# A change to a kernel

A Trainium2 kernel in raw Bass. Each change is traced through the code before it is run; then its result is given, and at the end why.

## The inputs

From the reference program:

~~~python
kernel_name = 'mk_prb_d1_jaxref_r4_b1caac'
_drawn_inputs = setup_inputs
def setup_inputs(seed: int=0):
    np.random.seed(seed)
    _w = jnp.asarray
    def _L0_attn_setup():
        import jax, jax.numpy as jnp
        import numpy as np
        H = 16
        G = 16
        R = 4
        WIN = 64
        NEG = -1000000000.0
        key = jax.random.key(seed)
        ks = jax.random.split(key, 9)
        dm, D = (256, 256 // H)
        s = 0.02
        return {'x': jax.random.normal(ks[0], (1, 512, dm), dtype=jnp.float32), 'Wq': jax.random.normal(ks[1], (dm, dm), dtype=jnp.float32) * s, 'Wk': jax.random.normal(ks[2], (dm, dm), dtype=jnp.float32) * s, 'Wv': jax.random.normal(ks[3], (dm, dm), dtype=jnp.float32) * s, 'Wo': jax.random.normal(ks[4], (dm, dm), dtype=jnp.float32) * s, 'Wck': jax.random.normal(ks[5], (G * D, D), dtype=jnp.float32) * s, 'Wcv': jax.random.normal(ks[6], (G * D, D), dtype=jnp.float32) * s, 'Wg': jax.random.normal(ks[7], (D, 3), dtype=jnp.float32) * s, 'bg': jnp.zeros((3,), dtype=jnp.float32)}
    _L0_attn_in = _L0_attn_setup()
    def _L0_ffn_setup():
        import jax, jax.numpy as jnp
        import numpy as np
        E = 8
        K = 2
        CAP_FACTOR = 1.0
        key = jax.random.key(seed)
        k0, k1, k2, k3 = jax.random.split(key, 4)
        B, S, M, H = (4, 512, 256, 1024)
        x = jax.random.normal(k0, (B, S, M), jnp.float32)
        wg = jax.random.normal(k1, (M, E), jnp.float32) * 0.02
        w1 = jax.random.normal(k2, (E, M, H), jnp.float32) * 0.02
        b1 = jnp.zeros((E, H), jnp.float32)
        w2 = jax.random.normal(k3, (E, H, M), jnp.float32) * 0.02
        b2 = jnp.zeros((E, M), jnp.float32)
        return {'x': x, 'wg': wg, 'w1': w1, 'b1': b1, 'w2': w2, 'b2': b2}
    _L0_ffn_in = _L0_ffn_setup()
    _d = {'L0_attn_x': _L0_attn_in['x'], 'L0_attn_Wq': _L0_attn_in['Wq'], 'L0_attn_Wk': _L0_attn_in['Wk'], 'L0_attn_Wv': _L0_attn_in['Wv'], 'L0_attn_Wo': _L0_attn_in['Wo'], 'L0_attn_Wck': _L0_attn_in['Wck'], 'L0_attn_Wcv': _L0_attn_in['Wcv'], 'L0_attn_Wg': _L0_attn_in['Wg'], 'L0_attn_bg': _L0_attn_in['bg'], 'L0_ffn_wg': _L0_ffn_in['wg'], 'L0_ffn_w1': _L0_ffn_in['w1'], 'L0_ffn_b1': _L0_ffn_in['b1'], 'L0_ffn_w2': _L0_ffn_in['w2'], 'L0_ffn_b2': _L0_ffn_in['b2']}
    _x0 = _d['L0_attn_x']
    _d['L0_attn_x'] = jax.random.normal(jax.random.fold_in(jax.random.key(seed), 1), (4, 2048, 256), dtype=_x0.dtype)
    del _x0
    return _d
def setup_inputs(seed=0):
    import zlib
    import numpy as np
    out = dict(_drawn_inputs(seed))
    spreads = {'L0_attn_bg': (0.0, 0.8), 'L0_ffn_b1': (0.0, 0.8), 'L0_ffn_b2': (0.0, 0.53)}
    factors = {'L0_attn_Wq': 8.0,
     'L0_attn_Wk': 8.0,
     'L0_attn_Wv': 6.656,
     'L0_attn_Wo': 6.631,
     'L0_attn_Wck': 8.0,
     'L0_attn_Wcv': 8.0,
     'L0_attn_Wg': 8.0,
     'L0_ffn_w1': 3.087}
    for name, (base, spread) in spreads.items():
        noise = np.random.default_rng([zlib.crc32(name.encode()), seed]).standard_normal(out[name].shape)
        drawn = base * np.exp(spread * noise) if base else spread * noise
        out[name] = jnp.asarray(drawn.astype(out[name].dtype))
    for name, factor in factors.items():
        out[name] = (out[name] * factor).astype(out[name].dtype)
    return out
~~~

## The kernel

This version passes the check below. Parts that the changes do not touch are left out, as marked.

~~~python
from contextlib import ExitStack
import concourse.bass as bass
from concourse import mybir
F32 = mybir.dt.float32
BF16 = mybir.dt.bfloat16
I32 = mybir.dt.int32
U32 = mybir.dt.uint32
ALU = mybir.AluOpType
ACT = mybir.ActivationFunctionType
AX = mybir.AxisListType
P = 128
B, T, DM = 4, 2048, 256
H, D = 16, 16
G = 16
NB = T // G
NT = T // P
CH = 512
# ... lines 18 to 53 left out
def step_plan(c, nxt, first=False):
# ... lines 55 to 61 left out
    ahead = ahead_of(nxt) if nxt is not None else []
    cost = {"scores": 430, "values": 900}
    room = sum(cost[b[0]] for b in base) - TAIL
    need, t = [], START
    for n_, (kind, r, kk) in enumerate(ahead):
# ... lines 67 to 71 left out
    for item in base:
        while done < len(ahead) and (need[done - RING] * scale if done >= RING else done * FIRST) <= pe:
            order.append(("ring",) + ahead[done])
# ... lines 75 to 78 left out
    order += [("ring",) + a for a in ahead[done:]]
# ... lines 80 to 91 left out
CONSUMER = {"scs": "A", "loc": "D", "S": "D", "maskT": "A", "out": "D"}
class Ring:
    def __init__(self):
        self.unit, self.freed, self.owners = 0, {"A": 0, "D": 0}, []
    def next(self, kind):
        before = self.owners[-RING] if len(self.owners) >= RING else None
        u = self.unit
        self.unit += 1
        self.freed[CONSUMER[kind]] += 1
        self.owners.append((CONSUMER[kind], self.freed[CONSUMER[kind]]))
# ... lines 102 to 109 left out
def ring_at_body():
    r = Ring()
    for kind, _, _ in PRO:
        r.next(kind)
    r.through([0])
    r.owners = [("D", r.freed["D"] - 1), ("A", r.freed["A"]), ("D", r.freed["D"])]
    return r
def ring_per_body():
    a, b = ring_at_body(), ring_at_body().through(range(1, 2 * NC + 1))
    return b.unit - a.unit, b.freed["A"] - a.freed["A"], b.freed["D"] - a.freed["D"]
RU, RA, RD = ring_per_body()
assert RU % RING == 0
UNITS_H = sum(units_of(c) for c in range(NC))
GROUPS_H = sum(c + 2 for c in range(NC))
def unit_before(ls):
    return sum(units_of(chunk_of(x)) for x in range(ls))
# ... lines 126 to 128 left out
def group_before(ls):
    return sum(chunk_of(x) + 2 for x in range(ls))
def land(eng, sem):
    eng.sem_inc(sem, 1)
def phase_a(nc, d, big):
    with ExitStack() as ctx:
        def sb(name, shape, dt=F32):
            return ctx.enter_context(nc.sbuf_tensor(name, shape, dt))
        def sem(name):
            return ctx.enter_context(nc.semaphore(name))
        bank = [ctx.enter_context(nc.psum_tensor(f"a_bank{i}", [P, CH], F32)) for i in range(8)]
        ident = sb("a_ident", [P, P])
        W = {n: sb(f"a_w{n}", [P, 2, DM]) for n in "qkv"}
        WCK = sb("a_wck", [P, G, P])
        WCV = sb("a_wcv", [P, G, P])
        WG = sb("a_wgate", [P, 3])
        WR = sb("a_wrouter", [P, 2, E])
        eps = sb("a_eps", [P, 1])
        xin = [sb(f"a_xin{i}", [P, 4, DM]) for i in range(2)]
        xn = [sb(f"a_xn{i}", [P, 4, DM]) for i in range(2)]
        xnT = [sb(f"a_xnT{i}", [P, 2, CH]) for i in range(2)]
        st = sb("a_st", [P, 4, 6])
        mv = sb("a_mv", [P, 4, 2])
        std = sb("a_std", [P, 4])
        rstd = sb("a_rstd", [P, 4])
        qT = sb("a_qT", [P, 2, CH])
        kT = sb("a_kT", [P, 2, T])
        vT = sb("a_vT", [P, 2, T])
        part = {n: [sb(f"a_{n}part{i}", [P, 3, 2, CH], BF16) for i in range(2)] for n in "qk"}
        rest = {n: sb(f"a_{n}rest", [P, 2, CH]) for n in "qk"}
        cpart = sb("a_cpart", [P, 3, 2, NB], BF16)
        crest = sb("a_crest", [P, 2, NB])
        vcT = sb("a_vcT", [P, 2, NB])
        const_in = sem("a_const_in")
        zeroed = sem("a_zeroed")
        x_in = [sem(f"a_x_in{i}") for i in range(2)]
        xn_out = [sem(f"a_xn_out{i}") for i in range(2)]
        part_out = [sem(f"a_part_out{i}") for i in range(2)]
        cpart_out = sem("a_cpart_out")
        stats1 = sem("a_stats1")
        stats = sem("a_stats")
        std_ok = sem("a_std_ok")
        rstd_ok = sem("a_rstd_ok")
        xn_ok = sem("a_xn_ok")
        ring_full = sem("a_ring_full")
        freed = {"A": sem("a_freed_act"), "D": sem("a_freed_dve")}
        proj = sem("a_proj")
        first_ok = sem("a_first_ok")
        rest_ok = sem("a_rest_ok")
        vT_ok = sem("a_vT_ok")
        second_ok = sem("a_second_ok")
# ... lines 180 to 195 stand in the diff
                "o (t p) m -> p (o t) m", p=P), xn[cc % 2][:, :, :]).then_inc(xn_out[cc % 2], 16)
        def store_parts(sp, b, cc):
            sp.wait_ge(third_ok, b * 18 + 4 * cc + 5)
            p = cc % 2
            for n, dst in (("q", "qp_d"), ("k", "kp_d")):
                for i in range(3):
                    sp.dma_start(d[dst][i, bass.ds(b * DM, DM), cc * CH:(cc + 1) * CH].rearrange(
                        "(f p) t -> p f t", p=P), part[n][p][:, i, :, :]).then_inc(part_out[p], 16)
        def d_v(b, cc, t2):
# ... lines 205 to 217 stand in the diff
        def _(sp):
            sp.dma_start(ident[:, :], d["ident_f"]).then_inc(const_in, 16)
            for n in "qkv":
                sp.dma_start(W[n][:, :, :], d["W" + n].rearrange("(k p) n -> p k n", p=P)).then_inc(const_in, 16)
            sp.dma_start(WR[:, :, :], d["wg"].rearrange("(k p) n -> p k n", p=P)).then_inc(const_in, 16)
            sp.wait_ge(zeroed, 2)
            for h in range(8):
                rows = slice(D * h, D * h + D)
                sp.dma_start(WG[rows, :], d["Wg"]).then_inc(const_in, 16)
                sp.dma_start(WCK[rows, :, rows], d["Wck"].rearrange("(g d) o -> d g o", d=D)).then_inc(const_in, 16)
                sp.dma_start(WCV[rows, :, rows], d["Wcv"].rearrange("(g d) o -> d g o", d=D)).then_inc(const_in, 16)
            with sp.Fori(0, B) as b:
                for cc in range(4):
                    p = cc % 2
                    sp.wait_ge(xn_ok, b * 4 + cc + 1)
                    sp.dma_start(xin[p][:, :, :], d["x"][bass.ds(b, 1), cc * CH:(cc + 1) * CH, :].rearrange(
                        "o (t p) m -> p (o t) m", p=P)).then_inc(x_in[p], 16)
                    if cc >= 1:
                        store_xn(sp, b, cc - 1)
                    if cc >= 2:
                        store_parts(sp, b, cc - 2)
                store_xn(sp, b, 3)
                store_parts(sp, b, 2)
                store_parts(sp, b, 3)
                sp.wait_ge(third_ok, b * 18 + 19)
                for i in range(3):
                    sp.dma_start(d["kp_d"][i, bass.ds(b * DM, DM), T:TK].rearrange("(f p) t -> p f t", p=P),
                                 cpart[:, i, :, :]).then_inc(cpart_out, 16)
            for p in range(2):
                sp.wait_ge(xn_out[p], 16 + 16 * 2 * B)
                sp.wait_ge(part_out[p], 96 + 96 * 2 * B)
            sp.wait_ge(cpart_out, 48 + 48 * B)
        @blk.gpsimd
        def _(pool):
            for p in range(2):
                pool.sem_inc(xn_out[p], 16)
                pool.sem_inc(part_out[p], 96)
            pool.sem_inc(cpart_out, 48)
            pool.sem_inc(third_ok, 1)
            with pool.Fori(0, B) as b:
                for cc in range(4):
                    p = cc % 2
                    for m, (n, f) in enumerate((n, f) for n in "qk" for f in range(2)):
                        pool.wait_ge(rest_ok, b * 18 + 4 * cc + m + 2)
                        if m == 0:
                            pool.wait_ge(part_out[p], b * 192 + 96 * (cc // 2) + 96)
                        land(pool, landed["P"])
                        pool.tensor_copy(part[n][p][:, 1, f, :], rest[n][:, f, :]).then_inc(second_ok, 1)
                        pool.wait_ge(second_ok, b * 18 + 4 * cc + m + 1)
                        pool.tensor_tensor(part[n][p][:, 2, f, :], rest[n][:, f, :], part[n][p][:, 1, f, :],
                                           ALU.subtract).then_inc(third_ok, 1)
                for f in range(2):
                    pool.wait_ge(rest_ok, b * 18 + 18 + f)
                    if f == 0:
                        pool.wait_ge(cpart_out, b * 48 + 48)
                    land(pool, landed["P"])
                    pool.tensor_copy(cpart[:, 1, f, :], crest[:, f, :]).then_inc(second_ok, 1)
                    pool.wait_ge(second_ok, b * 18 + 17 + f)
                    pool.tensor_tensor(cpart[:, 2, f, :], crest[:, f, :], cpart[:, 1, f, :],
                                       ALU.subtract).then_inc(third_ok, 1)
        @blk.scalar
        def _(act):
# ... lines 280 to 293 stand in the diff
                        if n == "q":
                            act.copy(qT[:, f, :], full[:, :])
                        else:
                            act.copy(kT[:, f, cc * CH:(cc + 1) * CH], full[:, :])
# ... lines 298 to 310 stand in the diff
            dve.memset(WCV[:, :, :], 0.0).then_inc(zeroed, 1)
            dve.memset(eps[:, :], EPS).then_inc(zeroed, 1)
            dve.sem_inc(freed["D"], 2)
            dve.sem_inc(xn_ok, 2)
# ... lines 315 to 342 stand in the diff
                        dve.scalar_tensor_tensor(rest[n][:, f, :], bank[2 + m][:, :], 0.25 if n == "q" else 1.0,
                                                 part[n][p][:, 0, f, :], ALU.mult, ALU.subtract).then_inc(rest_ok, 1)
# ... lines 345 to 386 stand in the diff
                        else:
                            pe.wait_ge(vT_ok, b * 8 + 2 * cc + 1)
                        for k in range(2):
# ... lines 390 to 417 stand in the diff
                        for g in range(G):
# ... lines 419 to 429 stand in the diff
            return ctx.enter_context(nc.sbuf_tensor(name, shape, dt))
        def sem(name):
            return ctx.enter_context(nc.semaphore(name))
        TT = N // P
        pref = [ctx.enter_context(nc.psum_tensor(f"r_pref{k}", [P, TT, E], F32)) for k in range(2)]
        tot = [ctx.enter_context(nc.psum_tensor(f"r_tot{k}", [P, TT, E], F32)) for k in range(2)]
        bgt = sb("r_bg", [P, 3])
        iota8 = sb("r_iota8", [P, E])
        tri = sb("r_tri", [P, P], BF16)
        ones = sb("r_ones", [P, P], BF16)
        onesf = sb("r_onesf", [P, TT])
        tok2 = sb("r_tok2", [P, TT, 2])
        tokid = sb("r_tokid", [P, TT], I32)
        ga = sb("r_ga", [P, TT, 3])
        gm = sb("r_gm", [P, TT])
        top8 = sb("r_top8", [P, TT, 8])
        idx = sb("r_idx", [P, TT, 8], U32)
        idxf = sb("r_idxf", [P, TT, 2])
        ex = sb("r_ex", [P, TT])
        oh = sb("r_oh", [P, 2, TT, E], BF16)
        incl = sb("r_incl", [P, 2, E, TT])
        rank = sb("r_rank", [P, TT, E])
        pos = sb("r_pos", [P, TT, 2])
        ok = sb("r_ok", [P, TT, 2])
# ... lines 454 to 457 left out
        const_in = sem("r_const_in")
        seq = sem("r_seq")
# ... lines 460 to 470 left out
        landed = {e: sem(f"r_landed_{e}") for e in "PDT"}
        blk = ctx.enter_context(nc.Block())
        @blk.sync
        def _(sp):
            sp.dma_start(bgt[:, :], d["bg"].partition_broadcast(P)).then_inc(const_in, 16)
            sp.dma_start(iota8[:, :], d["iota8"]).then_inc(const_in, 16)
            sp.dma_start(tri[:, :], d["tri"]).then_inc(const_in, 16)
            sp.dma_start(tok2[:, :, :], d["tok2"]).then_inc(const_in, 16)
            sp.dma_start(tokid[:, :], d["tokid"]).then_inc(const_in, 16)
# ... lines 480 to 483 left out
        def _(pe):
# ... lines 485 to 490 left out
        def _(act):
# ... lines 492 to 496 left out
        def _(dve):
            n = [0]
            def chain(ins):
                n[0] += 1
                ins.then_inc(seq, 1)
                dve.wait_ge(seq, n[0])
            GL = big["GL"]
# ... lines 504 to 506 left out
            dve.wait_ge(const_in, 80)
            chain(dve.scalar_tensor_tensor(ga[:, :, :], GL[:, :, 0:3], 1.0 / H,
                                           bgt[:, :].unsqueeze(1).to_broadcast([P, TT, 3]), ALU.mult, ALU.add))
            chain(dve.tensor_reduce(gm[:, :], ga[:, :, :], AX.X, ALU.max))
            dve.tensor_tensor(ga[:, :, :], ga[:, :, :], gm[:, :].unsqueeze(2).to_broadcast([P, TT, 3]),
                              ALU.subtract).then_inc(gates_in, 1)
# ... lines 513 to 523 left out
            dve.tensor_tensor(ex[:, :], top8[:, :, 1], top8[:, :, 0], ALU.subtract).then_inc(diff_in, 1)
            dve.wait_ge(gates_exp, 1)
            chain(dve.tensor_reduce(gm[:, :], ga[:, :, :], AX.X, ALU.add))
            chain(dve.reciprocal(gm[:, :], gm[:, :]))
            chain(dve.tensor_tensor(ga[:, :, :], ga[:, :, :], gm[:, :].unsqueeze(2).to_broadcast([P, TT, 3]), ALU.mult))
            chain(dve.memset(ga[0:G, :, :].rearrange("p (b t) g -> p b t g", b=B)[:, :, 0, 0:1], 0.0))
            for b in range(B):
                for j, br in enumerate((1, 0, 2)):
                    i = dve.tensor_copy(big["gates"][:, b * H:(b + 1) * H, :, j],
                                        ga[:, b * NT:(b + 1) * NT, br].unsqueeze(1).to_broadcast([P, H, NT]))
# ... lines 534 to 536 left out
            chain(dve.reciprocal(big["gk"][:, :, 0], gm[:, :]))
            chain(dve.tensor_tensor(big["gk"][:, :, 1], ex[:, :], big["gk"][:, :, 0], ALU.mult))
            dve.wait_ge(counted, 1)
            for k in range(2):
                for e in range(E):
                    i = dve.tensor_tensor_scan(out=incl[:, k, e, :], data0=onesf[:, :], data1=tot[k][:, :, e],
                                               initial=incl[:, 0, e, TT - 1:TT] if k else 0.0,
                                               op0=ALU.mult, op1=ALU.add)
                chain(i)
            for k in range(2):
                chain(dve.tensor_tensor(rank[:, :, :], incl[:, k, :, :].rearrange("p e t -> p t e"), pref[k][:, :, :], ALU.add))
                chain(dve.tensor_tensor(rank[:, :, :], rank[:, :, :], tot[k][:, :, :], ALU.subtract))
                chain(dve.tensor_tensor(rank[:, :, :], rank[:, :, :], oh[:, k, :, :], ALU.mult))
                chain(dve.tensor_reduce(pos[:, :, k], rank[:, :, :], AX.X, ALU.add))
            chain(dve.tensor_scalar(ok[:, :, :], pos[:, :, :], float(CAP), None, ALU.is_lt))
            chain(dve.tensor_tensor(big["gk"][:, :, :], big["gk"][:, :, :], ok[:, :, :], ALU.mult))
            chain(dve.tensor_scalar(pos[:, :, :], pos[:, :, :], float(CAP - 1), None, ALU.min))
            chain(dve.scalar_tensor_tensor(pos[:, :, :], idxf[:, :, :], float(CAP), pos[:, :, :], ALU.mult, ALU.add))
            chain(dve.tensor_copy(big["slot"][:, :, :], pos[:, :, :]))
            chain(dve.tensor_tensor(sc[:, :, :], pos[:, :, :], tok2[:, :, :], ALU.subtract))
            chain(dve.tensor_tensor(sc[:, :, :], sc[:, :, :], ok[:, :, :], ALU.mult))
            chain(dve.tensor_tensor(sc[:, :, :], sc[:, :, :], tok2[:, :, :], ALU.add))
            dve.tensor_copy(big["scat"][:, :, :], sc[:, :, :]).then_inc(slots, 1)
        @blk.gpsimd
        def _(pool):
            pool.wait_ge(slots, 1)
            pool.wait_ge(tab_zero, 16)
            with pool.Fori(0, TT // 8) as i:
                for p in range(2):
                    pool.tensor_copy(si[p][:, :, :], big["scat"][:, bass.ds(i * 8 + 4 * p, 4), :]).then_inc(si_ok, 1)
                    pool.tensor_copy(ti[p][:, :], tokid[:, bass.ds(i * 8 + 4 * p, 4)]).then_inc(si_ok, 1)
# ... lines 568 to 576 left out
def phase_b(nc, d, big):
    with ExitStack() as ctx:
        def sb(name, shape, dt=F32):
            return ctx.enter_context(nc.sbuf_tensor(name, shape, dt))
        def sem(name):
            return ctx.enter_context(nc.semaphore(name))
# ... lines 583 to 588 left out
        V, gates = big["V"], big["gates"]
# ... lines 590 to 610 left out
        ident = sb("b_ident", [P, P], BF16)
# ... lines 612 to 624 left out
        const_in = sem("b_const_in")
# ... lines 626 to 628 left out
        ring_full = sem("b_ring_full")
        freed = {"A": sem("b_freed_act"), "D": sem("b_freed_dve")}
# ... lines 631 to 661 left out
        landed = {e: sem(f"b_landed_{e}") for e in "PDT"}
        blk = ctx.enter_context(nc.Block())
        @blk.sync
        def _(sp):
            for n, t in consts:
                sp.dma_start(t[:], d[n]).then_inc(const_in, 16)
            for p in range(2):
                sp.dma_start(K[p][QK:ROWS, :], d["k_ones"]).then_inc(const_in, 16)
                sp.dma_start(KW[p][QK:ROWS, :], d["kw_ones"]).then_inc(const_in, 16)
            def load(head, p):
                for r, (a, b) in enumerate(((0, 0), (0, 1), (0, 2), (1, 0), (1, 1), (2, 0))):
                    rows = slice(D * r, D * r + D)
                    sp.dma_start(Q[p][rows, :], d["qp_d"][a, bass.ds(head * D, D), :]).then_inc(kq_in[p], 16)
                    sp.dma_start(K[p][rows, :], d["kp_d"][b, bass.ds(head * D, D), :]).then_inc(kq_in[p], 16)
                    sp.dma_start(KW[p][rows, :], d["kp_d"][b, bass.ds(head * D, D), 0:T]).then_inc(kq_in[p], 16)
# ... lines 677 to 686 left out
        def _(pe):
            def form_ring(kind, r, kk, c, p, mpar, u, before, n, first_load=None):
                out = ring[u % RING]
                if before is not None:
                    who, k = before
                    pe.wait_ge(freed[who], (n["ra"] if who == "A" else n["rd"]) + k)
# ... lines 693 to 736 left out
                i.then_inc(ring_full, 1)
# ... lines 738 to 744 left out
            def scores(c, u, slot, at_once, p, par, unit):
                pe.wait_ge(exp_ok, unit + (SLOTS if at_once else 1))
# ... lines 747 to 785 left out
            def step(n, ls, last):
# ... lines 787 to 792 left out
                for it in step_plan(c, nxt, ls == 0):
                    if it[0] == "ring":
                        _, kind, r, kk = it
# ... lines 796 to 820 left out
            pe.wait_ge(const_in, consts_total)
            pe.wait_ge(filled, 1)
            pe.sem_inc(pv_ok, 2)
# ... lines 824 to 840 left out
        def _(act):
            def ring_unit(kind, c, p, par, u, n, step):
                act.wait_ge(ring_full, n["ru"] + u + 1)
                out = ring[u % RING]
                if kind == "scs":
                    act.wait_ge(rep_ok, step + 1)
                    act.copy(scs[par][:, :, 4:4 + 32 * (c + 1)],
                             out[:, :].rearrange("p (t n) -> p t n", t=4)[:, :, 0:32 * (c + 1)]).then_inc(freed["A"], 1)
                else:
                    nb = 32 * (c + 1)
                    act.copy(maskT[par][0:nb, :], out[0:nb, :].bitcast(BF16)[:, 0:CH]).then_inc(freed["A"], 1)
            def max_rows(c, p, step):
                act.wait_ge(maxrow_full, step + 1)
                act.copy(Q[p][QK:ROWS, c * CH:(c + 1) * CH], accB[QK:ROWS, :]).then_inc(maxrow_ok, 1)
            def step(n, ls, last):
# ... lines 856 to 860 left out
                for it in step_plan(c, nxt, ls == 0):
                    if it[0] == "ring":
                        u, _ = rg.next(it[1])
# ... lines 864 to 867 left out
                    elif it[0] == "scores":
# ... lines 869 to 871 left out
                        act.wait_ge(s_full, n["unit"] + u0 + u + 1)
                        if u % 4 == 0:
                            act.wait_ge(pv_ok, n["group"] + g0 + g + 1)
                        at = (u % 4) * CH
                        act.activation(PR[(g0 + g) % 2][:, at:at + w], S[slot_of(ls, u)[0]][:, 0:w], ACT.Exp).then_inc(exp_ok, 1)
                act.wait_ge(pv_ok, n["group"] + g0 + c + 2 + 2)
                act.copy(accB_s[par][:, :], accB[0:64, :]).then_inc(accB_ok, 1)
            act.sem_inc(exp_ok, SLOTS)
            act.sem_inc(accB_ok, 1)
            act.sem_inc(maxrow_ok, 1)
            rg = Ring()
            n0 = body_starts(0)
            for kind, r, kk in PRO:
                u, _ = rg.next(kind)
# ... lines 886 to 897 left out
        def _(dve):
            def reduce_unit(kind, r, kk, c, par, u, n):
                dve.wait_ge(ring_full, n["ru"] + u + 1)
                out = ring[u % RING]
                if kind == "loc":
                    dve.tensor_reduce(mx[par][:, 2 * r:2 * r + 2, 2], out[:, 0:2 * LW].rearrange("p (t n) -> p t n", t=2),
                                      AX.X, ALU.max).then_inc(freed["D"], 1)
                else:
                    w = CH if kk < c else P * (r + 1)
                    dve.tensor_reduce(bm[par][:, r, 32 * kk:32 * kk + w // G],
                                      out[:, 0:w].rearrange("p (n g) -> p n g", g=G), AX.X, ALU.max).then_inc(freed["D"], 1)
            def choose(c, par, step, head, scs_count):
                nb = 32 * (c + 1)
                dve.wait_ge(freed["A"], scs_count)
# ... lines 912 to 930 left out
            def maxima(c, par, step, reduced):
                dve.wait_ge(selm_ok, step + 1)
                dve.wait_ge(freed["D"], reduced)
# ... lines 934 to 942 left out
                dve.tensor_scalar(parts[:, :, :, 0], mx[par][:, :, :], -1.0, None, ALU.mult).then_inc(mp1_ok, 1)
                dve.wait_ge(mp1_ok, step + 1)
                dve.scalar_tensor_tensor(mr[par][:, :, :], mx[par][:, :, :], -1.0, parts[:, :, :, 0], ALU.mult,
                                         ALU.subtract).then_inc(mr1_ok, 1)
# ... lines 947 to 949 left out
                dve.tensor_tensor(parts[:, :, :, 2], mr[par][:, :, :], parts[:, :, :, 1], ALU.subtract).then_inc(mp_ok, 1)
            def results(c, hp, par, u, n, s):
                dve.wait_ge(ring_full, n["ru"] + u + 1)
                ov = ring[u % RING][:, :].rearrange("p (t n) -> p t n", t=4)[:, :, 0:96].rearrange("p t (b e) -> p t b e", b=3)
                dve.reciprocal(rden[:, :, :], ov[:, :, :, D]).then_inc(rden_ok, 1)
                dve.wait_ge(rden_ok, s + 1)
                dve.tensor_tensor(wgt[:, :, :].unsqueeze(1), rden[:, :, :].unsqueeze(1),
                                  gates[:, bass.ds(n["head"] + hp, 1), 4 * c:4 * c + 4, :], ALU.mult).then_inc(wgt_ok, 1)
                dve.wait_ge(wgt_ok, s + 1)
                dve.wait_ge(att_ok, s + 1)
                dve.tensor_tensor(tmp[par][:, :, :, :], ov[:, :, :, 0:D],
                                  wgt[:, :, :].unsqueeze(3).to_broadcast([P, 4, 3, D]), ALU.mult).then_inc(freed["D"], 1)
            def step(n, ls, last):
# ... lines 963 to 967 left out
                for it in step_plan(c, nxt, ls == 0):
                    if it[0] == "ring":
                        _, kind, r, kk = it
                        u, _ = rg.next(kind)
# ... lines 972 to 992 left out
            dve.sem_inc(rep_ok, 2)
            dve.sem_inc(accS_ok, 1)
            dve.wait_ge(const_in, consts_total)
            rg = Ring()
            n0 = body_starts(0)
            for kind, r, kk in PRO:
                u, _ = rg.next(kind)
# ... lines 1000 to 1014 left out
            u, _ = rg.next("out")
            results(chunk_of(2 * NC - 1), 1, 1, u, body_starts(BH // 2 - 1), BH * NC - 1)
        @blk.gpsimd
        def _(pool):
            def values_of(head, p):
                land(pool, landed["P"])
                pool.tensor_copy(VH[p][:, :, 0:D].unsqueeze(1), V[:, bass.ds(head, 1), :, :]).then_inc(vh_ok, 1)
            def masks(c, par, step):
# ... lines 1023 to 1025 left out
                pool.tensor_scalar(selm[par][:, :, 0:nb], rep[par][:, :, 4:4 + nb], 1.0e38, NEG, ALU.is_lt,
                                   ALU.mult).then_inc(selm_ok, 1)
            def sum_up(ls, n):
                c, hp, par, s = chunk_of(ls), ls // NC, ls % 2, n["step"] + ls
                pool.wait_ge(freed["D"], n["rd"] + rg.freed["D"])
# ... lines 1031 to 1052 left out
            pool.sem_inc(att_ok, 2)
# ... lines 1054 to 1069 left out
def phase_c(nc, d):
    with ExitStack() as ctx:
        def two(name, shape, dt=F32):
            return [ctx.enter_context(nc.sbuf_tensor(f"c_{name}{i}", shape, dt)) for i in range(2)]
        def sem(name):
            return ctx.enter_context(nc.semaphore(name))
        bank = [ctx.enter_context(nc.psum_tensor(f"c_bank{i}", [P, CH], F32)) for i in range(8)]
        ident = ctx.enter_context(nc.sbuf_tensor("c_ident", [P, P], F32))
# ... lines 1078 to 1083 left out
        xT = two("xT", [P, 2, CH])
# ... lines 1085 to 1089 left out
        x_in = [sem(f"c_x_in{i}") for i in range(2)]
# ... lines 1091 to 1097 left out
        landed = {e: sem(f"c_landed_{e}") for e in "PDT"}
        blk = ctx.enter_context(nc.Block())
        @blk.sync
        def _(sp):
            sp.dma_start(ident[:, :], d["ident_f"]).then_inc(ident_in, 16)
            def load(e, p):
                sp.dma_start(w1[p][:, :, :].unsqueeze(1), d["w1"][bass.ds(e, 1)].rearrange("e (k p) n -> p e k n", p=P)).then_inc(w_in[p], 16)
                sp.dma_start(w2[p][:, :, :].unsqueeze(1), d["w2"][bass.ds(e, 1)].rearrange("e (k p) n -> p e k n", p=P)).then_inc(w_in[p], 16)
                sp.dma_start(b1[p][:, :].unsqueeze(1), d["b1"][bass.ds(e, 1)].rearrange("e (k p) -> p e k", p=P),
                             allow_slow_non_contiguous=True).then_inc(w_in[p], 16)
                sp.dma_start(b2[p][:, :], d["b2"][bass.ds(e, 1)].to_broadcast([P, DM])).then_inc(w_in[p], 16)
                sp.dma_start(ids[p][:, :], d["tab_d"][bass.ds(e * CAP, CAP), :].rearrange("(p t) o -> p (t o)", p=P)).then_inc(w_in[p], 16)
# ... lines 1110 to 1126 left out
        def _(pool):
# ... lines 1128 to 1142 left out
        def _(pe):
# ... lines 1144 to 1176 left out
        def _(act):
            act.sem_inc(h_ok, 4)
            act.sem_inc(xT0_ok, 1)
            with act.Fori(0, E // 2) as i:
                for p in range(2):
                    for cc in range(4):
# ... lines 1183 to 1186 left out
                        for j in range(NM8):
                            act.wait_ge(h_full, i * 64 + 8 * k + j + 1)
                            act.activation(hT[k % 2][:, j, :], bank[2 + j % 4][:, :], ACT.Relu,
                                           bias=b1[p][:, j:j + 1]).then_inc(h_ok, 1)
        @blk.vector
        def _(dve):
# ... lines 1193 to 1207 left out
def phase_d(nc, d, big):
    with ExitStack() as ctx:
        def two(name, shape, dt=F32):
            return [ctx.enter_context(nc.sbuf_tensor(f"d_{name}{i}", shape, dt)) for i in range(2)]
        def sem(name):
            return ctx.enter_context(nc.semaphore(name))
        bank = [ctx.enter_context(nc.psum_tensor(f"d_bank{i}", [P, CH], F32)) for i in range(4)]
        ident = ctx.enter_context(nc.sbuf_tensor("d_ident", [P, P], F32))
# ... lines 1216 to 1223 left out
        const_in = sem("d_const_in")
        x_in = [sem(f"d_x_in{i}") for i in range(2)]
# ... lines 1226 to 1235 left out
        landed = {e: sem(f"d_landed_{e}") for e in "PDT"}
        blk = ctx.enter_context(nc.Block())
        @blk.sync
        def _(sp):
# ... lines 1240 to 1255 left out
        def _(pool):
# ... lines 1257 to 1271 left out
        def _(pe):
# ... lines 1273 to 1296 left out
        def _(act):
# ... lines 1298 to 1306 left out
        def _(dve):
# ... lines 1308 to 1332 left out
def build(nc, d, upto="D"):
    TT = N // P
    with ExitStack() as ctx:
        def sb(name, shape, dt=F32):
            return ctx.enter_context(nc.sbuf_tensor(name, shape, dt))
        big = {
            "V": sb("V", [P, BH, TP, D]),
# ... lines 1340 to 1364 left out
    before = mask((np.arange(WIN)[None, :] + P - p) > WIN)
# ... lines 1366 to 1424 left out
~~~

## The check

Each version is built for the chip and then run in the instruction-level simulator with its race detector on. The run must end, and the outputs must be finite and agree with the reference within bounds. A version can fail by a data race, a semaphore race, a deadlock, NaN or inf, wrong values, a read of memory that it has not written, or a refusal by the build. The simulator fills memory that was never written with NaN and refuses most reads of bytes that still belong to an earlier tile. The race detector takes semaphore waits and drains, with what follows from them, as order. Queue order serves between TensorE's matmuls and transposes, except in the row-tile case below; on another engine it does not order a compute instruction's write after an earlier compute instruction's read, whatever the distance. It also counts as data races, when nothing orders them, two engines on one PSUM bank and 32-partition quadrant, reads included; two matmuls from different row tiles of one tiling mode into one bank and quadrant; and two Pool instructions in which different Q7 cores both read or both write the same 16 partitions, the cores being counted from each operand's start partition. A wait on an engine's compute instruction covers its earlier compute instructions. Most reads of SBUF or PSUM bytes last written under another tensor's name are refused, padding included.

## Change 1, to the kernel above

~~~diff
--- before.py
+++ after.py
@@ -180,16 +180,23 @@
         third_ok = sem("a_third_ok")
         c1_ok = sem("a_c1_ok")
         vcT_ok = sem("a_vcT_ok")
-        per_chunk = [("xT0", "A"), ("xT1", "D"), ("gr", "D"), ("vt0", "A"), ("vt1", "D")]
-        seq = per_chunk * 4 + [("kcvc", "D"), ("vcT", "D")]
-        UB, AB, DB = len(seq), sum(s[1] == "A" for s in seq), sum(s[1] == "D" for s in seq)
-        names = [s[0] for s in seq]
-        def unit(cc, name):
-            return 5 * cc + names.index(name)
-        def freed_upto(u, who):
-            if u >= 0:
-                return sum(s[1] == who for s in seq[:u + 1])
-            return -sum(s[1] == who for s in seq[UB + u + 1:])
+        owner = {"xT0": "A", "xT1": "D", "gr": "D", "vt0": "A", "vt1": "D", "kcvc": "D", "vcT": "D"}
+        def units(last):
+            out = []
+            for cc in range(4):
+                if not (last and cc == 3):
+                    out += [("xT0", cc + 1), ("xT1", cc + 1)]
+                out += [("gr", cc), ("vt0", cc), ("vt1", cc)]
+            return out + [("kcvc", 0), ("vcT", 0)]
+        UB = len(units(False))
+        AB = sum(owner[n] == "A" for n, _ in units(False))
+        DB = UB - AB
+        def full_count(b, name, cc, last):
+            return b * UB + 2 + units(last).index((name, cc)) + 1
+        def ring_bank(name, cc, last):
+            return bank[units(last).index((name, cc)) % 2]
+        def freed_count(b, who, upto, last):
+            return b * (AB if who == "A" else DB) + 3 + sum(owner[n] == who for n, _ in units(last)[:upto])
         def store_xn(sp, b, cc):
             sp.wait_ge(xn_ok, b * 4 + cc + 3)
             sp.dma_start(d["xn_d"][bass.ds(b, 1), cc * CH:(cc + 1) * CH, :].rearrange(
@@ -205,13 +212,6 @@
             return big["V"][:, bass.ds(b * H, H), 4 * cc + 2 * t2:4 * cc + 2 * t2 + 2, :].rearrange("p h t e -> p t h e")
         def put_v(copy, dst, src):
             return copy(dst, src[:, :].rearrange("p (t h e) -> p t h e", t=2, h=H))
-        def dve_last(dve, i, b):
-            i.then_inc(rest_ok, 1)
-            dve.wait_ge(rest_ok, b * 18 + 19)
-            dve.sem_inc(freed["D"], 1)
-            dve.wait_ge(ring_full, b * UB + UB)
-            dve.tensor_copy(big["V"][:, bass.ds(b * H, H), NT, :],
-                            bank[1][:, 0:DM].rearrange("p (h e) -> p h e", h=H)).then_inc(freed["D"], 1)
         landed = {e: sem(f"a_landed_{e}") for e in "PDT"}
         blk = ctx.enter_context(nc.Block())
         @blk.sync
@@ -280,14 +280,16 @@
             act.sem_inc(freed["A"], 2)
             act.sem_inc(std_ok, 1)
             act.wait_ge(zeroed, 3)
-            with act.Fori(0, B) as b:
+            def deviation(k):
+                act.wait_ge(stats, k + 1)
+                act.wait_ge(rstd_ok, k + 1)
+                act.activation(std[:, :], mv[:, :, 1], ACT.Sqrt, bias=eps[:, :]).then_inc(std_ok, 1)
+            def batch(b, last):
                 for cc in range(4):
                     p = cc % 2
-                    act.wait_ge(stats, b * 4 + cc + 1)
-                    act.wait_ge(rstd_ok, b * 4 + cc + 1)
-                    act.activation(std[:, :], mv[:, :, 1], ACT.Sqrt, bias=eps[:, :]).then_inc(std_ok, 1)
-                    act.wait_ge(ring_full, b * UB + unit(cc, "xT0") + 1)
-                    act.copy(xnT[p][:, 0, :], bank[unit(cc, "xT0") % 2][:, :]).then_inc(freed["A"], 1)
+                    ahead = not (last and cc == 3)
+                    if ahead:
+                        deviation(b * 4 + cc + 1)
                     for m, (n, f) in enumerate((n, f) for n in "qk" for f in range(2)):
                         act.wait_ge(proj, b * 24 + 6 * cc + m + 1)
                         full = bank[2 + m]
@@ -298,13 +300,22 @@
                         act.wait_ge(part_out[p], b * 192 + 96 * (cc // 2) + 96)
                         act.activation(part[n][p][:, 0, f, :], full[:, :], ACT.Copy,
                                        scale=0.25 if n == "q" else 1.0).then_inc(first_ok, 1)
-                    act.wait_ge(ring_full, b * UB + unit(cc, "vt0") + 1)
-                    put_v(act.copy, d_v(b, cc, 0), bank[unit(cc, "vt0") % 2]).then_inc(freed["A"], 1)
-                act.wait_ge(ring_full, b * UB + UB - 1)
+                    if ahead:
+                        act.wait_ge(ring_full, full_count(b, "xT0", cc + 1, last))
+                        act.copy(xnT[1 - p][:, 0, :], ring_bank("xT0", cc + 1, last)[:, :]).then_inc(freed["A"], 1)
+                    act.wait_ge(ring_full, full_count(b, "vt0", cc, last))
+                    put_v(act.copy, d_v(b, cc, 0), ring_bank("vt0", cc, last)).then_inc(freed["A"], 1)
+                act.wait_ge(ring_full, full_count(b, "kcvc", 0, last))
                 act.wait_ge(cpart_out, b * 48 + 48)
                 act.wait_ge(vcT_ok, b + 1)
                 for f in range(2):
                     act.copy(cpart[:, 0, f, :], bank[0][:, f * NB:(f + 1) * NB]).then_inc(first_ok, 1)
+            deviation(0)
+            act.wait_ge(ring_full, 1)
+            act.copy(xnT[0][:, 0, :], bank[0][:, :]).then_inc(freed["A"], 1)
+            with act.Fori(0, B - 1) as b:
+                batch(b, False)
+            batch(B - 1, True)
         @blk.vector
         def _(dve):
             dve.memset(WCK[:, :, :], 0.0).then_inc(zeroed, 1)
@@ -315,28 +326,31 @@
             dve.sem_inc(rstd_ok, 1)
             dve.sem_inc(rest_ok, 1)
             dve.sem_inc(vT_ok, 1)
-            with dve.Fori(0, B) as b:
+            def normalise(b, cc):
+                k, p = b * 4 + cc, cc % 2
+                dve.wait_ge(x_in[p], b * 32 + 16 * (cc // 2) + 16)
+                dve.wait_ge(std_ok, k + 1)
+                for t in range(4):
+                    dve.bn_stats(st[:, t, :], xin[p][:, t, :]).then_inc(stats1, 1)
+                dve.wait_ge(stats1, k * 4 + 4)
+                land(dve, landed["D"])
+                for t in range(4):
+                    i = dve.bn_aggr(mv[:, t, :], st[:, t, :])
+                i.then_inc(stats, 1)
+                dve.wait_ge(std_ok, k + 2)
+                dve.reciprocal(rstd[:, :], std[:, :]).then_inc(rstd_ok, 1)
+                dve.wait_ge(rstd_ok, k + 2)
+                dve.wait_ge(xn_out[p], b * 32 + 16 * (cc // 2) + 16)
+                for t in range(4):
+                    i = dve.tensor_scalar(xn[p][:, t, :], xin[p][:, t, :], mv[:, t, 0:1], rstd[:, t:t + 1],
+                                          ALU.subtract, ALU.mult)
+                i.then_inc(xn_ok, 1)
+            def batch(b, last):
                 for cc in range(4):
                     p = cc % 2
-                    dve.wait_ge(x_in[p], b * 32 + 16 * (cc // 2) + 16)
-                    dve.wait_ge(std_ok, b * 4 + cc + 1)
-                    for t in range(4):
-                        dve.bn_stats(st[:, t, :], xin[p][:, t, :]).then_inc(stats1, 1)
-                    dve.wait_ge(stats1, b * 16 + 4 * cc + 4)
-                    land(dve, landed["D"])
-                    for t in range(4):
-                        i = dve.bn_aggr(mv[:, t, :], st[:, t, :])
-                    i.then_inc(stats, 1)
-                    dve.wait_ge(std_ok, b * 4 + cc + 2)
-                    dve.reciprocal(rstd[:, :], std[:, :]).then_inc(rstd_ok, 1)
-                    dve.wait_ge(rstd_ok, b * 4 + cc + 2)
-                    dve.wait_ge(xn_out[p], b * 32 + 16 * (cc // 2) + 16)
-                    for t in range(4):
-                        i = dve.tensor_scalar(xn[p][:, t, :], xin[p][:, t, :], mv[:, t, 0:1], rstd[:, t:t + 1],
-                                              ALU.subtract, ALU.mult)
-                    i.then_inc(xn_ok, 1)
-                    dve.wait_ge(ring_full, b * UB + unit(cc, "xT1") + 1)
-                    dve.tensor_copy(xnT[p][:, 1, :], bank[unit(cc, "xT1") % 2][:, :]).then_inc(freed["D"], 1)
+                    ahead = not (last and cc == 3)
+                    if ahead:
+                        normalise(b, cc + 1)
                     for m, (n, f) in enumerate((n, f) for n in "qk" for f in range(2)):
                         dve.wait_ge(first_ok, b * 18 + 4 * cc + m + 1)
                         dve.wait_ge(third_ok, b * 18 + 4 * cc + 1)
@@ -345,42 +359,53 @@
                     for f in range(2):
                         dve.wait_ge(proj, b * 24 + 6 * cc + 5 + f)
                         dve.tensor_copy(vT[:, f, cc * CH:(cc + 1) * CH], bank[6 + f][:, :]).then_inc(vT_ok, 1)
-                    dve.wait_ge(ring_full, b * UB + unit(cc, "gr") + 1)
+                    if ahead:
+                        dve.wait_ge(ring_full, full_count(b, "xT1", cc + 1, last))
+                        dve.tensor_copy(xnT[1 - p][:, 1, :], ring_bank("xT1", cc + 1, last)[:, :]).then_inc(freed["D"], 1)
+                    dve.wait_ge(ring_full, full_count(b, "gr", cc, last))
                     dve.tensor_copy(big["GL"][:, bass.ds(b * NT + 4 * cc, 4), :],
-                                    bank[unit(cc, "gr") % 2][:, 0:4 * 11].rearrange("p (t e) -> p t e", t=4)
+                                    ring_bank("gr", cc, last)[:, 0:4 * 11].rearrange("p (t e) -> p t e", t=4)
                                     ).then_inc(freed["D"], 1)
-                    dve.wait_ge(ring_full, b * UB + unit(cc, "vt1") + 1)
-                    put_v(dve.tensor_copy, d_v(b, cc, 1), bank[unit(cc, "vt1") % 2]).then_inc(freed["D"], 1)
-                dve.wait_ge(ring_full, b * UB + UB - 1)
+                    dve.wait_ge(ring_full, full_count(b, "vt1", cc, last))
+                    put_v(dve.tensor_copy, d_v(b, cc, 1), ring_bank("vt1", cc, last)).then_inc(freed["D"], 1)
+                dve.wait_ge(ring_full, full_count(b, "kcvc", 0, last))
                 dve.tensor_copy(vcT[:, :, :], bank[0][:, 2 * NB:4 * NB].rearrange("p (f n) -> p f n", f=2)).then_inc(vcT_ok, 1)
                 for f in range(2):
                     dve.wait_ge(first_ok, b * 18 + 18)
                     dve.wait_ge(third_ok, b * 18 + 17)
-                    i = dve.tensor_tensor(crest[:, f, :], bank[0][:, f * NB:(f + 1) * NB], cpart[:, 0, f, :], ALU.subtract)
-                    if f == 0:
-                        i.then_inc(rest_ok, 1)
-                dve_last(dve, i, b)
+                    dve.tensor_tensor(crest[:, f, :], bank[0][:, f * NB:(f + 1) * NB], cpart[:, 0, f, :],
+                                      ALU.subtract).then_inc(rest_ok, 1)
+                dve.wait_ge(rest_ok, b * 18 + 19)
+                dve.sem_inc(freed["D"], 1)
+                dve.wait_ge(ring_full, full_count(b, "vcT", 0, last))
+                dve.tensor_copy(big["V"][:, bass.ds(b * H, H), NT, :],
+                                bank[1][:, 0:DM].rearrange("p (h e) -> p h e", h=H)).then_inc(freed["D"], 1)
+            normalise(0, 0)
+            dve.wait_ge(ring_full, 2)
+            dve.tensor_copy(xnT[0][:, 1, :], bank[1][:, :]).then_inc(freed["D"], 1)
+            with dve.Fori(0, B - 1) as b:
+                batch(b, False)
+            batch(B - 1, True)
         @blk.tensor
         def _(pe):
-            def ring_wait(b, u):
-                if u - 2 >= 0:
-                    who = seq[u - 2][1]
+            def ring_wait(b, name, cc, last):
+                u = units(last).index((name, cc))
+                if u >= 2:
+                    who = owner[units(last)[u - 2][0]]
+                    pe.wait_ge(freed[who], freed_count(b, who, u - 1, last))
                 else:
-                    who = seq[UB + u - 2][1]
-                pe.wait_ge(freed[who], b * (AB if who == "A" else DB) + 2 + freed_upto(u - 2, who))
-            pe.wait_ge(const_in, 16 * 29)
-            with pe.Fori(0, B) as b:
+                    pe.wait_ge(freed["D"], freed_count(b, "D", 0, last) + u - 1)
+            def transpose_xn(cc, f, out):
+                for t in range(4):
+                    i = pe.transpose(out[:, t * P:(t + 1) * P], xn[cc % 2][:, t, f * P:(f + 1) * P], ident[:, :])
+                i.then_inc(ring_full, 1)
+            def batch(b, last):
                 for cc in range(4):
                     p = cc % 2
-                    pe.wait_ge(xn_ok, b * 4 + cc + 3)
-                    for f in range(2):
-                        u = unit(cc, f"xT{f}")
-                        ring_wait(b, u)
-                        for t in range(4):
-                            i = pe.transpose(bank[u % 2][:, t * P:(t + 1) * P], xn[p][:, t, f * P:(f + 1) * P], ident[:, :])
-                        i.then_inc(ring_full, 1)
-                    pe.wait_ge(freed["A"], b * AB + 2 + freed_upto(unit(cc, "xT0"), "A"))
-                    pe.wait_ge(freed["D"], b * DB + 2 + freed_upto(unit(cc, "xT1"), "D"))
+                    ahead = not (last and cc == 3)
+                    at = units(last).index(("xT1", cc)) + 1 if cc else 0
+                    pe.wait_ge(freed["A"], freed_count(b, "A", at, last))
+                    pe.wait_ge(freed["D"], freed_count(b, "D", at, last))
                     for m, (n, f) in enumerate((n, f) for n in "qkv" for f in range(2)):
                         if m < 4:
                             pe.wait_ge(rest_ok, b * 18 + (4 * cc + m - 3 if cc else 0) + 1)
@@ -390,28 +415,33 @@
                             i = pe.matmul(bank[2 + m][:, :], W[n][:, k, f * P:(f + 1) * P], xnT[p][:, k, :],
                                           start=(k == 0), stop=(k == 1))
                         i.then_inc(proj, 1)
-                    u = unit(cc, "gr")
-                    ring_wait(b, u)
+                    if ahead:
+                        pe.wait_ge(xn_ok, b * 4 + cc + 4)
+                        for f in range(2):
+                            ring_wait(b, f"xT{f}", cc + 1, last)
+                            transpose_xn(cc + 1, f, ring_bank(f"xT{f}", cc + 1, last))
+                    ring_wait(b, "gr", cc, last)
+                    out = ring_bank("gr", cc, last)
                     pe.wait_ge(first_ok, b * 18 + 4 * cc + 2)
                     for t in range(4):
                         for f in range(2):
-                            pe.matmul(bank[u % 2][:, 11 * t:11 * t + 3], qT[:, f, t * P:(t + 1) * P], WG[:, :],
+                            pe.matmul(out[:, 11 * t:11 * t + 3], qT[:, f, t * P:(t + 1) * P], WG[:, :],
                                       start=(f == 0 and t == 0), stop=(f == 1), skip_group_check=True)
                         for k in range(2):
-                            i = pe.matmul(bank[u % 2][:, 11 * t + 3:11 * t + 11], xnT[p][:, k, t * P:(t + 1) * P],
+                            i = pe.matmul(out[:, 11 * t + 3:11 * t + 11], xnT[p][:, k, t * P:(t + 1) * P],
                                           WR[:, k, :], start=False, stop=(k == 1), skip_group_check=True)
                     i.then_inc(ring_full, 1)
                     pe.wait_ge(vT_ok, b * 8 + 2 * cc + 3)
                     for t2 in range(2):
-                        u = unit(cc, f"vt{t2}")
-                        ring_wait(b, u)
+                        ring_wait(b, f"vt{t2}", cc, last)
+                        out = ring_bank(f"vt{t2}", cc, last)
                         for t in range(2):
                             for f in range(2):
-                                i = pe.transpose(bank[u % 2][:, t * DM + f * P:t * DM + (f + 1) * P],
+                                i = pe.transpose(out[:, t * DM + f * P:t * DM + (f + 1) * P],
                                                  vT[:, f, cc * CH + (2 * t2 + t) * P:cc * CH + (2 * t2 + t + 1) * P],
                                                  ident[:, :])
                         i.then_inc(ring_full, 1)
-                ring_wait(b, UB - 2)
+                ring_wait(b, "kcvc", 0, last)
                 for w, (src, wt) in enumerate(((kT, WCK), (vT, WCV))):
                     for f in range(2):
                         v = src[:, f, :].rearrange("p (n g) -> p g n", g=G)
@@ -419,11 +449,18 @@
                             i = pe.matmul(bank[0][:, (2 * w + f) * NB:(2 * w + f + 1) * NB], wt[:, g, :], v[:, g, :],
                                           start=(g == 0 and w == 0 and f == 0), stop=(g == G - 1), skip_group_check=True)
                 i.then_inc(ring_full, 1)
-                ring_wait(b, UB - 1)
+                ring_wait(b, "vcT", 0, last)
                 pe.wait_ge(vcT_ok, b + 1)
                 for f in range(2):
                     i = pe.transpose(bank[1][:, f * P:(f + 1) * P], vcT[:, f, :], ident[:, :])
                 i.then_inc(ring_full, 1)
+            pe.wait_ge(const_in, 16 * 29)
+            pe.wait_ge(xn_ok, 3)
+            for f in range(2):
+                transpose_xn(0, f, bank[f])
+            with pe.Fori(0, B - 1) as b:
+                batch(b, False)
+            batch(B - 1, True)
 def phase_r(nc, d, big):
     with ExitStack() as ctx:
         def sb(name, shape, dt=F32):
~~~

### Trace

1. Hunks in order.
- Ring tables: `units(last)`, `owner`, `UB/AB/DB`, `full_count`, `ring_bank`, `freed_count` replace `seq`/`unit`/`freed_upto`. They touch banks 0 and 1, `ring_full` and `freed`.
- `dve_last` is removed and later inlined.
- ACT: `deviation(k)`; `batch` computes the next chunk's deviation ahead and copies into `xnT[1 - p]`; a preamble, `Fori(0, B - 1)`, and a peeled last batch. Touches `std`, `stats`, `rstd_ok`, `std_ok`.
- DVE: `normalise(b, cc)` is moved one chunk ahead, to the top of each trip. Touches `x_in`, `st`, `mv`, `rstd`, `xn`, `xn_out`, `xn_ok`.
- DVE tail: `xT1(cc+1)`, `gr`, `vt1`, `kcvc`, `vcT` with the new counts.
- PE: `ring_wait`, `transpose_xn`, transposes of chunk cc+1 after the projections of chunk cc, preamble transposes, peeled batch.
- The `sp` and `gpsimd` blocks are not in the diff.

2. Ring counts. `units(False)` is four groups of five plus two, so UB = 22, with AB = 8 (xT0, vt0) and DB = 14. `units(True)` drops two, giving 20.
The preamble gives two `ring_full` increments. Unit 0 of batch 0 therefore completes at 3, and `full_count(0,"xT0",1)` = 0+2+0+1 = 3. Batch 1 unit 0 is 25 = 2+22+1.
Banks: kcvc is index 20 (18 in the last batch), so bank 0; vcT is 21 (19), so bank 1. These match the literal `bank[0]` and `bank[1]`. The numbering closes.

3. Does `ring_wait` for u = 0, b = 0 miss the owner of bank 0? It waits only `freed["D"]` >= 3+0-1 = 2, which is true from `dve.sem_inc(freed["D"], 2)`, while the preamble's bank 0 is read by ACT.
At cc = 0, earlier on the PE queue, stand `pe.wait_ge(freed["A"], freed_count(b, "A", at, last))` with at = 0, value 3, and the same for D. ACT starts at 2 and reaches 3 only with the preamble copy. Those two waits close it. For b = 1 they are 11 and 17, which cover all of batch 0, kcvc and vcT included.

4. Is `xnT[1 - p]` overwritten under a PE read? At cc = 1, ACT writes `xnT[0]` for chunk 2 after `full_count(0,"xT0",2)` = 8. PE issues those transposes after the projections of chunk 1, so after the `gr` matmuls of chunk 0. MATMULs complete in program order by the Trainium skill's TensorE page, so the wait covers the reads of `xnT[0]`.
The `gr` unit of chunk 1 reads `xnT[1]`, the other buffer. Closed.

5. Buffers of `normalise`. `xn[1]` is rewritten for chunk 3 at cc = 2. DVE waited at the end of cc = 0 for `full_count("xT1", 1)`, so the PE reads of chunk 1 are over, and `xn_out[1]` >= 32 covers the store.
`mv` and `rstd` were last read by the previous `tensor_scalar`, whose `xn_ok` PE awaited before the `ring_full` that DVE awaited. `mv` as read by ACT is covered by `std_ok` >= k+1 (initial 1, one per deviation). `std` is covered by `rstd_ok` >= k+1. `st` is covered through `stats` and then `std_ok`. No race found here.

6. Can the loads feed a normaliser that runs one chunk ahead? SP, per batch, for cc = 0..3: wait `xn_ok`, load, `store_xn(cc - 1)`, and `store_parts(cc - 2)` from cc = 2. After the four come `store_xn(sp, b, 3)`, `store_parts(sp, b, 2)`, `store_parts(sp, b, 3)`, a wait for `third_ok` >= b*18+19, and the cpart stores. Only then comes the next batch's load.
First trips, b = 0:
- Chunk 0: the load needs `xn_ok` >= 1 and the initial value is 2.
- DVE cc = 0, `normalise(0,1)`: `x_in[1]` >= 16. The SP load of chunk 1 needs `xn_ok` >= 2, already true. Passes.
- DVE cc = 1, `normalise(0,2)`: `x_in[0]` >= 32. The SP load of chunk 2 needs `xn_ok` >= 3, after chunk 0. `store_xn(0)` before it needs 3. Passes.
- DVE cc = 2, `normalise(0,3)`: `x_in[1]` >= 32. SP first passes `store_xn(1)` (`xn_ok` >= 4) and `store_parts(0)` (`third_ok` >= 5), fed by the chunk 0 rests that DVE issued in trip cc = 0. Passes.

7. Trip cc = 3 of batch 0. `ahead` = not (False and True) = True, so DVE calls `normalise(0, 4)`: k = 4, p = 0, and
`dve.wait_ge(x_in[p], b * 32 + 16 * (cc // 2) + 16)` = 0+32+16 = 48.
`x_in[0]` has received 16 from chunk 0 and 16 from chunk 2, so 32. No printed increment seeds `x_in`, and the passing code's first wait for it was 16. The third 16 is the load of batch 1, chunk 0.

8. Can SP reach that load? `store_xn(0,3)` needs `xn_ok` >= 6 = 2+4 chunks, met by chunk 3. `store_parts(0,2)` needs `third_ok` >= 13 = 1+12, met by the Pool work of chunks 0 to 2.
`store_parts(0,3)` needs `third_ok` >= 0+12+5 = 17. Pool must then complete the four subtractions of chunk 3.
Pool at cc = 3, m = 0 waits `rest_ok` >= 0+12+0+2 = 14. `rest_ok` is 1 initially plus 12 from chunks 0 to 2, so 13. The 14th is DVE's `scalar_tensor_tensor(rest[n]...)` of trip cc = 3, which stands after `normalise(b, cc + 1)` in that trip.
So DVE waits for SP, SP for Pool, and Pool for DVE.

9. Could another engine supply the 14th `rest_ok`? Its printed increments are all by DVE: the initial `sem_inc`, the q/k rests and the crest subtractions. `third_ok` comes from Pool alone. The DVE queue is strict FIFO by the Trainium skill's PSUM page, and a wait stalls that engine's stream, so the rest cannot overtake.
ACT at cc = 3 also stops in `deviation(4)`: `stats` >= 5, while DVE has given 4. PE finishes the chunk 3 projections (`rest_ok` up to 13 is enough) apart from any wait on vT, then stops at `xn_ok` >= 7 with the value at 6. Nothing breaks the cycle.

10. Does SP's next-batch load carry any earlier path? `with sp.Fori(0, B) as b` is unchanged, and one queue runs its body in order. The load stands at the top of the next iteration, after the 19-count of `third_ok`. In the older order DVE normalised batch 1 only after finishing batch 0, so that held.

11. Remaining places. The inlined tail gives `rest_ok` two increments, then waits b*18+19: 1+16+2 = 19 for b = 0. Consistent. The peeled batch uses integer b = 3 in the same slices, and its cc = 3 has no `ahead`, so that batch alone has no such wait.

12. Weighing: the ring counts, banks and buffer reuse up to trip 2 of batch 0 show no race. In trip 3 of batch 0 the wait `x_in[0]` >= 48 depends, through `third_ok` >= 17 and `rest_ok` >= 14, on a DVE instruction behind it. This holds on every schedule, so the forecast is a hang in phase A, with DVE, SP, Pool, ACT and PE all left waiting.

Verdict before the run: it deadlocks (chance of passing: 2 in 100).

### Result

The version deadlocked.

~~~text
DeadlockException: Deadlock detected!
simulate(): machine quiescent with 5 timeline(s) still parked — deadlock:
  Core 0: DVE waits for SP, SP waits for PL, PL waits for DVE.
  The program has branches, so an instruction said to be still to come may never run.
  Core 0: DVE is stuck at I-1062 (EventSemaphore, just before kernel.py:334): a_x_in0 (Sem102) is 32 and must be >= 48. SP I-96 (DMACopy, kernel.py:233) adds 16 on each pass of its loop, and SP is stuck in that loop at I-9705; 1 more instruction would add to it.
  Core 0: SP is stuck at I-9705 (FusedRegOps, just before kernel.py:209): a_third_ok (Sem122) is 13 and must be >= 17. PL I-322 (TensorTensor, kernel.py:267) adds 1 on each pass of its loop, and PL is stuck in that loop at I-408; 17 more instructions would add to it.
  Core 0: PL is stuck at I-408 (EventSemaphore, just before kernel.py:265): a_rest_ok (Sem119) is 13 and must be >= 14. DVE I-841 (TensorScalarPtr, kernel.py:357) adds 1 on each pass of its loop, and DVE is stuck in that loop at I-1062; 35 more instructions would add to it.
  Core 0: PE is stuck at I-1624 (RegisterAlu, just before kernel.py:400): a_xn_ok (Sem113) is 6 and must be >= 7. DVE I-834 (TensorScalarPtr, kernel.py:345) adds 1 on each pass of its loop, and DVE is stuck in that loop at I-1062; 6 more instructions would add to it.
  Core 0: ACT is stuck at I-615 (EventSemaphore, just before kernel.py:286): a_stats (Sem110) is 4 and must be >= 5. DVE I-824 (BNStatsAggregate, kernel.py:338) adds 1 on each pass of its loop, and DVE is stuck in that loop at I-1062; 6 more instructions would add to it.
~~~

## Trying a fix

Steps 7 and 8 found it: DVE stands at `a_x_in0` 32 of 48 in `normalise(b, cc + 1)`; SP at `a_third_ok` 13 of 17 in `store_parts(sp, b, 3)`; PL at `a_rest_ok` 13 of 14. The load of the next batch's chunk 0 must precede those stores, so SP's loads need the same lead.

~~~diff
--- before.py
+++ after.py
@@ -227,10 +227,13 @@
                 sp.dma_start(WCK[rows, :, rows], d["Wck"].rearrange("(g d) o -> d g o", d=D)).then_inc(const_in, 16)
                 sp.dma_start(WCV[rows, :, rows], d["Wcv"].rearrange("(g d) o -> d g o", d=D)).then_inc(const_in, 16)
-            with sp.Fori(0, B) as b:
+            def load(b, cc):
+                p, c4 = cc % 2, cc % 4
+                sp.wait_ge(xn_ok, b * 4 + cc + 1)
+                sp.dma_start(xin[p][:, :, :], d["x"][bass.ds(b + cc // 4, 1), c4 * CH:(c4 + 1) * CH, :].rearrange(
+                    "o (t p) m -> p (o t) m", p=P)).then_inc(x_in[p], 16)
+            def batch(b, last):
                 for cc in range(4):
-                    p = cc % 2
-                    sp.wait_ge(xn_ok, b * 4 + cc + 1)
-                    sp.dma_start(xin[p][:, :, :], d["x"][bass.ds(b, 1), cc * CH:(cc + 1) * CH, :].rearrange(
-                        "o (t p) m -> p (o t) m", p=P)).then_inc(x_in[p], 16)
+                    if not (last and cc == 3):
+                        load(b, cc + 1)
                     if cc >= 1:
                         store_xn(sp, b, cc - 1)
@@ -244,4 +247,8 @@
                     sp.dma_start(d["kp_d"][i, bass.ds(b * DM, DM), T:TK].rearrange("(f p) t -> p f t", p=P),
                                  cpart[:, i, :, :]).then_inc(cpart_out, 16)
+            load(0, 0)
+            with sp.Fori(0, B - 1) as b:
+                batch(b, False)
+            batch(B - 1, True)
             for p in range(2):
                 sp.wait_ge(xn_out[p], 16 + 16 * 2 * B)
~~~

The third load into `xin[0]` now needs only `xn_ok` >= 5, after chunk 2 is normalised, and `third_ok` >= 5 from an earlier store. `store_xn` of chunk 2 then brings `xn_out[0]` to 48, so `normalise(0, 4)` can finish and the rests follow. Each batch still gets four loads. The new risks are the `b + cc // 4` address and a fault at the batch boundary that the deadlock hid; the recounted ring and buffer waits show none. Chance of passing: 87 in 100.

The patched version passed the check.

The run confirms that the cycle is gone and that the `b + cc // 4` address and the batch boundary hold in the simulator; the patched version was not run on a chip. The patch cures the fault: all four normalisations stay one chunk ahead, and `load(b, 4)` waits for nothing that `store_xn(sp, b, 2)` does not. Code order suggests that any place after `load(b, 3)` and before `store_parts(sp, b, 3)` would also do; before the load of chunk 2 it would not, since `load(b, 4)` waits until chunk 2 is normalised.

## Why change 1 failed

The rule comes from the code: a queue that waits for a load deadlocks when the load stands, on its own queue, behind a wait that needs work the first queue has still to issue. Before the change, DVE asked for a batch's first load only after its last rests of the previous batch, so SP's late load was safe. A chip would hang too (not run); the Trainium skill's page on debugging hangs names unsatisfiable semaphore waits as a cause.

The trace in hindsight. Steps 7 and 8 decided it, and both hold; the message also bears out what step 9 says of ACT and PE.

Recounted: UB 22, AB 8, DB 14, and 20 units in the last batch, hold.

The result settles the doubt whether SP could reach the next load early. Steps 3 to 5 and 11, on races and counts, are not settled by the stopped run; the patched version passing supports them in the simulator. No deciding step rested on left-out lines.

To carry over. When a consumer is moved one chunk ahead across a loop boundary, follow the producer queue to the load it now needs, and check that no wait before that load depends on work the consumer queues later.
